# Zeroing of one half of the stacked query buffer in the first batch: which engine does it and when

A Trainium2 kernel in raw Bass, reviewed for correctness before it was run.

## The reference

~~~python
import numpy as np
import jax
import jax.numpy as jnp
def _softmax(x, axis=-1):
    return jax.nn.softmax(x, axis=axis)
def _gelu(x):
    return jax.nn.gelu(x, approximate=True)
def _silu(x):
    return jax.nn.silu(x)
def _sigmoid(x):
    return jax.nn.sigmoid(x)
def _layernorm(x, axis=-1, eps=1e-05):
    m = jnp.mean(x, axis=axis, keepdims=True)
    v = jnp.var(x, axis=axis, keepdims=True)
    return (x - m) / jnp.sqrt(v + eps)
def _scatter_add(tgt, idx, src, axis=0):
    return tgt.at[idx].add(src)
def _segment_sum(src, seg, n):
    return jax.ops.segment_sum(src, seg, n)
kernel_name = 'mk_xattn_ffn_d1_seqx_r4_8a5a5f'
def setup_inputs(seed: int=0):
    np.random.seed(seed)
    _w = jnp.asarray
    def _rec_inputs():
        import jax
        import jax.numpy as jnp
        _rk = jax.random.key(seed)
        x = -0.0002928 + 1 * jax.random.normal(jax.random.fold_in(_rk, 1), (8, 512, 256), jnp.float32)
        _lenS = 512 - jax.random.randint(jax.random.fold_in(_rk, 7), (8,), 0, max(1, 512 // 4) + 1, jnp.int32)
        _lenS2 = 512 - jax.random.randint(jax.random.fold_in(_rk, 8), (8,), 0, max(1, 512 // 4) + 1, jnp.int32)
        _ctx_1024P = jax.random.normal(jax.random.fold_in(_rk, 11), (8, 16, 256), jnp.float32)
        _ctx_1024c = jax.random.dirichlet(jax.random.fold_in(_rk, 511), 0.3 * jnp.ones((16,), jnp.float32), (8, 512))
        _ctx_1024t = jnp.einsum('bsk,bkd->bsd', _ctx_1024c, _ctx_1024P)
        _ctx_1024t = _ctx_1024t * jax.lax.rsqrt(jnp.mean(jnp.square(_ctx_1024t)) + 1e-12) * 0.953939
        ctx_1024 = -1.39393e-06 + 0.999914 * (_ctx_1024t + 0.3 * jax.random.normal(jax.random.fold_in(_rk, 611), (8, 512, 256), jnp.float32))
        return (x, ctx_1024)
    x, ctx_1024 = _rec_inputs()
    def _L0_xattn_setup():
        import jax, jax.numpy as jnp
        import numpy as np
        EPS_BACKEND = 1e-06
        NORM_EPS = 1e-06
        NUM_HEADS = 4
        def _mlstm_forward(q, k, v, ig_kernel, ig_bias, fg_kernel, fg_bias, outnorm_weight):
            B, S, E = q.shape
            NH = ig_bias.shape[0]
            DH = E // NH
            gate_input = jnp.concatenate([q, k, v], axis=-1)
            igate = gate_input @ ig_kernel + ig_bias
            fgate = gate_input @ fg_kernel + fg_bias
            qh = q.reshape(B, S, NH, DH).transpose(0, 2, 1, 3)
            kh = k.reshape(B, S, NH, DH).transpose(0, 2, 1, 3)
            vh = v.reshape(B, S, NH, DH).transpose(0, 2, 1, 3)
            ig = igate.transpose(0, 2, 1)
            fg = fgate.transpose(0, 2, 1)
            log_fg = jax.nn.log_sigmoid(fg)
            cums = jnp.concatenate([jnp.zeros((B, NH, 1), log_fg.dtype), jnp.cumsum(log_fg, axis=-1)], axis=-1)
            fg_mat = cums[..., :, None] - cums[..., None, :]
            mask = jnp.tril(jnp.ones((S + 1, S + 1), bool))
            fg_mat = jnp.where(mask, fg_mat, -jnp.inf)[..., 1:, 1:]
            log_D = fg_mat + ig[..., None, :]
            max_log_D = jnp.max(log_D, axis=-1, keepdims=True)
            D = jnp.exp(log_D - max_log_D)
            qk = jnp.einsum('bnsd,bntd->bnst', qh, kh) / jnp.sqrt(jnp.float32(DH))
            C = qk * D
            normalizer = jnp.maximum(jnp.abs(C.sum(-1, keepdims=True)), jnp.exp(-max_log_D))
            h = jnp.einsum('bnst,bntd->bnsd', C / (normalizer + EPS_BACKEND), vh)
            h = h.transpose(0, 2, 1, 3)
            mean = h.mean(-1, keepdims=True)
            var = h.var(-1, keepdims=True)
            hn = (h - mean) * jax.lax.rsqrt(var + NORM_EPS) * outnorm_weight
            return hn.reshape(B, S, E)
        key = jax.random.key(seed)
        ks = jax.random.split(key, 8)
        B, S, E, NH = (2, 512, 256, NUM_HEADS)
        DH = E // NH
        q = jax.random.normal(ks[0], (B, S, E), jnp.float32)
        k = jax.random.normal(ks[1], (B, S, E), jnp.float32)
        v = jax.random.normal(ks[2], (B, S, E), jnp.float32)
        ig_kernel = jax.random.normal(ks[3], (3 * E, NH), jnp.float32) * 0.02
        fg_kernel = jax.random.normal(ks[4], (3 * E, NH), jnp.float32) * 0.02
        ig_bias = jax.random.normal(ks[5], (NH,), jnp.float32) * 0.1
        fg_bias = jnp.linspace(3.0, 6.0, NH, dtype=jnp.float32)
        outnorm_weight = jnp.ones((NH, DH), jnp.float32)
        return {'q': q, 'k': k, 'v': v, 'ig_kernel': ig_kernel, 'ig_bias': ig_bias, 'fg_kernel': fg_kernel, 'fg_bias': fg_bias, 'outnorm_weight': outnorm_weight}
    _L0_xattn_all = _L0_xattn_setup()
    _L0_xattn_in = {k: v for k, v in _L0_xattn_all.items() if k in ('ig_kernel', 'ig_bias', 'fg_kernel', 'fg_bias', 'outnorm_weight')}
    del _L0_xattn_all
    def _L0_ffn_setup():
        import jax, jax.numpy as jnp
        import numpy as np
        B, S, D, H, M, E, K = (4, 256, 256, 16, 2, 8, 2)
        KD = D // H
        F = 2 * D
        EPS = 1e-06
        def _ln(x, g, b):
            m = jnp.mean(x, axis=-1, keepdims=True)
            v = jnp.mean(jnp.square(x - m), axis=-1, keepdims=True)
            return (x - m) * jax.lax.rsqrt(v + EPS) * g + b
        key = jax.random.key(seed)
        ks = jax.random.split(key, 12)
        r = lambda i, shape: jax.random.normal(ks[i], shape, jnp.float32) * 0.02
        return {'x': jax.random.normal(ks[0], (B, S, D), jnp.float32), 'ln1_g': jnp.ones((D,), jnp.float32), 'ln1_b': jnp.zeros((D,), jnp.float32), 'ln2_g': jnp.ones((D,), jnp.float32), 'ln2_b': jnp.zeros((D,), jnp.float32), 'mha_wq': r(1, (M, D, H, KD)), 'mha_bq': jnp.zeros((M, H, KD), jnp.float32), 'mha_wk': r(2, (M, D, H, KD)), 'mha_bk': jnp.zeros((M, H, KD), jnp.float32), 'mha_wv': r(3, (M, D, H, KD)), 'mha_bv': jnp.zeros((M, H, KD), jnp.float32), 'mha_wo': r(4, (M, H, KD, D)), 'mha_bo': jnp.zeros((M, D), jnp.float32), 'mha_rw': r(5, (D, M)), 'mha_rb': jnp.zeros((M,), jnp.float32), 'ffn_rw': r(6, (D, E)), 'ffn_rb': jnp.zeros((E,), jnp.float32), 'fw1': r(7, (E, D, F)), 'fw2': r(8, (E, F, D))}
    _L0_ffn_all = _L0_ffn_setup()
    _L0_ffn_in = {k: v for k, v in _L0_ffn_all.items() if k in ('ln1_g', 'ln1_b', 'ln2_g', 'ln2_b', 'mha_wq', 'mha_bq', 'mha_wk', 'mha_bk', 'mha_wv', 'mha_bv', 'mha_wo', 'mha_bo', 'mha_rw', 'mha_rb', 'ffn_rw', 'ffn_rb', 'fw1', 'fw2')}
    del _L0_ffn_all
    return {'x': x, 'ctx_1024': ctx_1024, 'L0_xattn_ig_kernel': _L0_xattn_in['ig_kernel'], 'L0_xattn_ig_bias': _L0_xattn_in['ig_bias'], 'L0_xattn_fg_kernel': _L0_xattn_in['fg_kernel'], 'L0_xattn_fg_bias': _L0_xattn_in['fg_bias'], 'L0_xattn_outnorm_weight': _L0_xattn_in['outnorm_weight'], 'L0_ffn_ln1_g': _L0_ffn_in['ln1_g'], 'L0_ffn_ln1_b': _L0_ffn_in['ln1_b'], 'L0_ffn_ln2_g': _L0_ffn_in['ln2_g'], 'L0_ffn_ln2_b': _L0_ffn_in['ln2_b'], 'L0_ffn_mha_wq': _L0_ffn_in['mha_wq'], 'L0_ffn_mha_bq': _L0_ffn_in['mha_bq'], 'L0_ffn_mha_wk': _L0_ffn_in['mha_wk'], 'L0_ffn_mha_bk': _L0_ffn_in['mha_bk'], 'L0_ffn_mha_wv': _L0_ffn_in['mha_wv'], 'L0_ffn_mha_bv': _L0_ffn_in['mha_bv'], 'L0_ffn_mha_wo': _L0_ffn_in['mha_wo'], 'L0_ffn_mha_bo': _L0_ffn_in['mha_bo'], 'L0_ffn_mha_rw': _L0_ffn_in['mha_rw'], 'L0_ffn_mha_rb': _L0_ffn_in['mha_rb'], 'L0_ffn_ffn_rw': _L0_ffn_in['ffn_rw'], 'L0_ffn_ffn_rb': _L0_ffn_in['ffn_rb'], 'L0_ffn_fw1': _L0_ffn_in['fw1'], 'L0_ffn_fw2': _L0_ffn_in['fw2']}
def reference(x, ctx_1024, L0_xattn_ig_kernel, L0_xattn_ig_bias, L0_xattn_fg_kernel, L0_xattn_fg_bias, L0_xattn_outnorm_weight, L0_ffn_ln1_g, L0_ffn_ln1_b, L0_ffn_ln2_g, L0_ffn_ln2_b, L0_ffn_mha_wq, L0_ffn_mha_bq, L0_ffn_mha_wk, L0_ffn_mha_bk, L0_ffn_mha_wv, L0_ffn_mha_bv, L0_ffn_mha_wo, L0_ffn_mha_bo, L0_ffn_mha_rw, L0_ffn_mha_rb, L0_ffn_ffn_rw, L0_ffn_ffn_rb, L0_ffn_fw1, L0_ffn_fw2):
    import jax
    import jax.numpy as jnp
    def _L0_xattn_ref(q, k, v, ig_kernel, ig_bias, fg_kernel, fg_bias, outnorm_weight):
        import jax, jax.numpy as jnp
        import numpy as np
        EPS_BACKEND = 1e-06
        NORM_EPS = 1e-06
        NUM_HEADS = 4
        def _mlstm_forward(q, k, v, ig_kernel, ig_bias, fg_kernel, fg_bias, outnorm_weight):
            B, S, E = q.shape
            NH = ig_bias.shape[0]
            DH = E // NH
            gate_input = jnp.concatenate([q, k, v], axis=-1)
            igate = gate_input @ ig_kernel + ig_bias
            fgate = gate_input @ fg_kernel + fg_bias
            qh = q.reshape(B, S, NH, DH).transpose(0, 2, 1, 3)
            kh = k.reshape(B, S, NH, DH).transpose(0, 2, 1, 3)
            vh = v.reshape(B, S, NH, DH).transpose(0, 2, 1, 3)
            ig = igate.transpose(0, 2, 1)
            fg = fgate.transpose(0, 2, 1)
            log_fg = jax.nn.log_sigmoid(fg)
            cums = jnp.concatenate([jnp.zeros((B, NH, 1), log_fg.dtype), jnp.cumsum(log_fg, axis=-1)], axis=-1)
            fg_mat = cums[..., :, None] - cums[..., None, :]
            mask = jnp.tril(jnp.ones((S + 1, S + 1), bool))
            fg_mat = jnp.where(mask, fg_mat, -jnp.inf)[..., 1:, 1:]
            log_D = fg_mat + ig[..., None, :]
            max_log_D = jnp.max(log_D, axis=-1, keepdims=True)
            D = jnp.exp(log_D - max_log_D)
            qk = jnp.einsum('bnsd,bntd->bnst', qh, kh) / jnp.sqrt(jnp.float32(DH))
            C = qk * D
            normalizer = jnp.maximum(jnp.abs(C.sum(-1, keepdims=True)), jnp.exp(-max_log_D))
            h = jnp.einsum('bnst,bntd->bnsd', C / (normalizer + EPS_BACKEND), vh)
            h = h.transpose(0, 2, 1, 3)
            mean = h.mean(-1, keepdims=True)
            var = h.var(-1, keepdims=True)
            hn = (h - mean) * jax.lax.rsqrt(var + NORM_EPS) * outnorm_weight
            return hn.reshape(B, S, E)
        return _mlstm_forward(q, k, v, ig_kernel, ig_bias, fg_kernel, fg_bias, outnorm_weight)
    def _L0_ffn_ref(x, ln1_g, ln1_b, ln2_g, ln2_b, mha_wq, mha_bq, mha_wk, mha_bk, mha_wv, mha_bv, mha_wo, mha_bo, mha_rw, mha_rb, ffn_rw, ffn_rb, fw1, fw2):
        import jax, jax.numpy as jnp
        import numpy as np
        B, S, D, H, M, E, K = (4, 256, 256, 16, 2, 8, 2)
        KD = D // H
        F = 2 * D
        EPS = 1e-06
        def _ln(x, g, b):
            m = jnp.mean(x, axis=-1, keepdims=True)
            v = jnp.mean(jnp.square(x - m), axis=-1, keepdims=True)
            return (x - m) * jax.lax.rsqrt(v + EPS) * g + b
        n1 = _ln(x, ln1_g, ln1_b)
        mha_probs = jax.nn.softmax(jnp.mean(n1, axis=1) @ mha_rw + mha_rb, axis=-1)
        q = jnp.einsum('btd,mdhk->mbhtk', n1, mha_wq) + mha_bq[:, None, :, None, :]
        kk = jnp.einsum('btd,mdhk->mbhtk', n1, mha_wk) + mha_bk[:, None, :, None, :]
        v = jnp.einsum('btd,mdhk->mbhtk', n1, mha_wv) + mha_bv[:, None, :, None, :]
        scores = jnp.einsum('mbhtk,mbhsk->mbhts', q, kk) / jnp.sqrt(jnp.float32(KD))
        attn = jax.nn.softmax(scores, axis=-1)
        ctx = jnp.einsum('mbhts,mbhsk->mbthk', attn, v)
        mha_out = jnp.einsum('mbthk,mhkd->mbtd', ctx, mha_wo) + mha_bo[:, None, None, :]
        x = x + jnp.einsum('mbtd,bm->btd', mha_out, mha_probs)
        n2 = _ln(x, ln2_g, ln2_b)
        ffn_probs = jax.nn.softmax(jnp.mean(n2, axis=1) @ ffn_rw + ffn_rb, axis=-1)
        topk_p, topk_i = jax.lax.top_k(ffn_probs, K)
        topk_p = topk_p / jnp.sum(topk_p, axis=-1, keepdims=True)
        sw1 = fw1[topk_i]
        sw2 = fw2[topk_i]
        h = jax.nn.gelu(jnp.einsum('btd,bkdf->bktf', n2, sw1), approximate=False)
        eo = jnp.einsum('bktf,bkfd->bktd', h, sw2)
        return x + jnp.einsum('bktd,bk->btd', eo, topk_p)
    x = x + _L0_xattn_ref(_layernorm(x, axis=-1), ctx_1024, ctx_1024, L0_xattn_ig_kernel, L0_xattn_ig_bias, L0_xattn_fg_kernel, L0_xattn_fg_bias, L0_xattn_outnorm_weight)
    x = x + _L0_ffn_ref(_layernorm(x, axis=-1), L0_ffn_ln1_g, L0_ffn_ln1_b, L0_ffn_ln2_g, L0_ffn_ln2_b, L0_ffn_mha_wq, L0_ffn_mha_bq, L0_ffn_mha_wk, L0_ffn_mha_bk, L0_ffn_mha_wv, L0_ffn_mha_bv, L0_ffn_mha_wo, L0_ffn_mha_bo, L0_ffn_mha_rw, L0_ffn_mha_rb, L0_ffn_ffn_rw, L0_ffn_ffn_rb, L0_ffn_fw1, L0_ffn_fw2)
    return x
_drawn_inputs = setup_inputs
def setup_inputs(seed=0):
    import zlib
    import numpy as np
    out = dict(_drawn_inputs(seed))
    spreads = {'L0_xattn_outnorm_weight': (1.0, 0.2),
     'L0_ffn_ln1_g': (1.0, 0.6),
     'L0_ffn_ln1_b': (0.0, 0.739),
     'L0_ffn_ln2_g': (1.0, 0.6),
     'L0_ffn_ln2_b': (0.0, 1.674),
     'L0_ffn_mha_bq': (0.0, 0.8),
     'L0_ffn_mha_bk': (0.0, 2.0),
     'L0_ffn_mha_bv': (0.0, 0.591),
     'L0_ffn_mha_bo': (0.0, 0.525),
     'L0_ffn_mha_rb': (0.0, 2.0),
     'L0_ffn_ffn_rb': (0.0, 0.763)}
    factors = {'L0_xattn_ig_bias': 64.0,
     'L0_ffn_mha_wq': 8.0,
     'L0_ffn_mha_wk': 8.0,
     'L0_ffn_mha_wv': 8.0,
     'L0_ffn_mha_wo': 4.731,
     'L0_ffn_mha_rw': 8.0,
     'L0_ffn_ffn_rw': 4.834,
     'L0_ffn_fw1': 2.711}
    for name, (base, spread) in spreads.items():
        noise = np.random.default_rng([zlib.crc32(name.encode()), seed]).standard_normal(out[name].shape)
        drawn = base * np.exp(spread * noise) if base else spread * noise
        out[name] = jnp.asarray(drawn.astype(out[name].dtype))
    for name, factor in factors.items():
        out[name] = (out[name] * factor).astype(out[name].dtype)
    return out
~~~

## The kernel before

This version passed the check below.

Parts that the change does not touch are left out, as marked.

~~~python
from collections import defaultdict
from contextlib import ExitStack
import numpy as np
import concourse.bass as bass
from concourse import mybir
F32 = mybir.dt.float32
BF16 = mybir.dt.bfloat16
U32 = mybir.dt.uint32
ALU = mybir.AluOpType
ACT = mybir.ActivationFunctionType
AX = mybir.AxisListType.X
P = 128
class Side:
    def __init__(self, pieces, slots):
        self.pieces, self.slots = pieces, slots
        self.due = next(pieces, None)
    def upto(self, slot):
        while self.due is not None and self.slots[self.due] <= slot:
            self.due = next(self.pieces, None)
    def rest(self):
        for _ in self.pieces:
            pass
# ... lines 23 to 70 left out
def build(nc, d, out):
    B, S, E = d["x"].shape
    NT = S // P
    KC = E // P
    NH = d["ig_bias"].shape[0]
    DH = E // NH
    NG = NH * NT
    M, _, H, KD = d["wq"].shape
    HC = P // KD
    NX = d["ffn_rb"].shape[0]
    FF = d["fw1"].shape[2]
    FC = FF // P
    TOPK = 2
    QUAD = 4
    NQ = M * H // QUAD
    TERMS_K = (0, 0, 1, 1, 0, 2)
    TERMS_Q = (0, 1, 0, 1, 2, 0)
    TERMS = (TERMS_K, TERMS_Q)
    HALF = P // 2
    MAIN = HALF // KD
    HALVES = (slice(0, HALF), slice(HALF, P))
    SPARE = (slice(2, HALF, HALF // 2), slice(HALF + 2, P, HALF // 2))
    PAIRS = QUAD // 2
    UNITS = PAIRS * NT
    HP = HC // 2
    VW = KD + 1
    EARLY = 8
    TILES = QUAD * NT
    ctx = ExitStack()
    with ctx:
        def sb(name, shape, dt=F32):
            return ctx.enter_context(nc.sbuf_tensor(name, shape, dt))
        def sem(name):
            return ctx.enter_context(nc.semaphore(name))
        psum = ctx.enter_context(nc.psum_tensor("psum", [P, 8, 512], F32))
# ... lines 106 to 108 left out
        GI = 32
# ... lines 110 to 142 left out
        AW = NH * (DH + 1)
# ... lines 144 to 160 left out
        kst = sb("kst", [P, 2, M * H // 2, S], BF16)
        qst = sb("qst", [P, 2, M * H // 2, S], BF16)
        vst = sb("vst", [P, NT, M * H, VW])
        lift = sb("lift", [P, 2])
# ... lines 165 to 170 left out
        CHOICE = 2 * 2 * 3 * HP * P
        chosen = prob[:].rearrange("p g j s -> p (g j s)").bitcast(BF16)[:, 0:CHOICE].rearrange(
            "p (w r j h k) -> p w r j h k", w=2, r=2, j=3, h=HP)
        ctxs = sb("ctxs", [P, S])
        wraw = ctxs[:, 0:6 * KC * NH].rearrange("p (c g h) -> p c g h", c=3 * KC, g=2)
# ... lines 176 to 225 left out
        G_dram = nc.dram_tensor("G_dram", (NH, S), F32, kind="Internal").ap()
        in_gates, in_weights, in_ctx, in_x = sem("in_gates"), sem("in_weights"), sem("in_ctx"), sem("in_x")
        consts, zeroed, ones, vec_setup = sem("consts"), sem("zeroed"), sem("ones"), sem("vec_setup")
        cleared = sem("cleared")
        shaped = sem("shaped")
        ones_in, choice_made, folded_q = sem("ones_in"), sem("choice_made"), sem("folded_q")
# ... lines 232 to 240 left out
        PIECES = [(m, w, c) for m in range(M) for c in range(KC) for w in range(2)]
# ... lines 242 to 255 left out
        VB = 7
# ... lines 257 to 260 left out
        SLOTS = NQ * TILES
        weights_in = 16 * (1 + 4 + 3 * M + 2 * M + M + M + 1 + 1 + 1 + 1 + 1)
        stack_loads = 16 * 2 * len(TERMS_K)
        CARRY, MADE = 9, 118
        VALUES, COPY, TURN = 0, 3, 7
        LATER, SENT = 1, 1
        FIRST = dict(
            PE_A=slots(-8, "kT0:4 kT1:0 qT0:0 qT1:0 gates:5 gsum:22 cols:20 cd0:4 cd1:2 st0:0 st1:0 st2 num0:0 num1:9 "
                           "num2:0 num3:23 n1T0 n1T1:2 p0 p1:7 p2:9 p3:14 pv0:11 pv1:0 logits"),
            PE_C={},
            PE_S=slots(-1, "p3:3 pv0:2 pv1 p4:3 p5:6 p6:6 p7:8 v0:14 v1"),
            DVE_A=slots(-8, "bn0:0 bn1:0 bn2:0 bn3:0 var:0 qn0:0 qn1:0 qn2:0 qn3:8 fa:8 lf:2 F:3 g G:2 M:7 cols:3 "
# ... lines 273 to 275 left out
            DVE_C={},
            DVE_S=slots(0, "s3:5 s4:7 s5:10 s6 s7"),
            ACT_A=slots(-8, "kT0:4 kT1:0 qT0:3 qT1:0 gpart grow1 grow0:6 fa:20 mask00:0 mask01 mask02:2 mask03 mask10:0 "
                            "mask11:0 mask12:0 mask13:0 mask20:0 mask21:0 mask22:2 mask23:0 mask30:6 mask31:3 mask32:0 "
                            "mask33 decexp:17 sq0:2 sq1:21 n1T0:0 n1T1:2 p0:2 p1:13 p2:11 p3:5 pv0:11 pv1:0 logits"),
            ACT_C={},
            ACT_S=slots(-1, "p3:3 pv0:2 pv1 p4:4 p5:5 p6:7 p7:7 v0:15 v1"),
            POOL_A=slots(-8, "pw:19 vcopy:12 mask0:0 mask1:0 mask2:0 mask3:0 vw:22 hw:0 hs:0 hn:10 x2:16 r1:24 r5:15 "
                             "s0:6 s1:0 s2:3 s3"),
            POOL_C={},
            POOL_S=slots(7, "s3:4 s4:0 s5:22 s6:6 s7"),
            SP_A=slots(-8, "ctx:0 x:14 gi:13 G:63 s0:13 s1:19 s2:4 s3"),
            SP_C={},
            SP_S=slots(0, "s3:17 s4 s5:24 s6:8 s7"),
            AHEAD="3103010200000310100120002002010211010011120000000100000012000200"
                  "0000010400000010010110101100301010000000010100020002010010000000")
        MIDDLE = dict(
            PE_A=slots(2, "kT0:5 kT1:2 qT0:0 qT1:2 gates:2 gsum:16 cols:15 cd0:3 cd1:2 st0:0 st1:0 st2:4 num0:6 num1:4 "
                          "num2:0 num3:19 n1T0:0 n1T1:2 p0:6 p1:3 p2:10 p3:0 pv0:24 pv1:0 logits"),
            PE_C=slots(-1, "cxT00:14 cxT01:0 cxT10:0 cxT11 wo0:0 wo1:4 wo2 wo3:22 mean:0 n2T0:6 n2T1:5 logits:6 hid00 "
                           "hid01:2 hid02:0 hid03:0 eo00:6 eo01:4 eo02:0 eo03:3 hid10 hid11:0 hid12:0 hid13 eo10:2 "
                           "eo11:7 eo12:10 eo13"),
            PE_S=slots(5, "p4 p5:16 p6:0 p7:16 v0:15 v1"),
            DVE_A=slots(1, "bn0:0 bn1:0 bn2:0 bn3 var qn0:0 qn1 qn2 qn3:8 fa lf:2 F:3 g G:2 M:7 cols gend:3 dec:11 "
# ... lines 300 to 302 left out
            DVE_C=slots(14, "wo0:0 wo1:4 wo2:2 wo3:2 bn0:4 bn1:0 bn2:0 bn3:4 var:7 n20:0 n21 n22:0 n23:9 mean:6 "
                            "logits:0 topk:9 acc00:9 acc01:0 acc02:0 acc03:5 acc10:2 acc11:8 acc12:9 acc13"),
            DVE_S=slots(5, "s4:3 s5:15 s6:3 s7"),
            ACT_A=slots(3, "kT0:4 kT1:2 qT0:0 qT1:2 gpart:2 grow1:0 grow0 fa:17 mask00:0 mask01:0 mask02:0 mask03 "
                           "mask10:0 mask11:4 mask12:3 mask13:0 mask20:0 mask21:0 mask22:0 mask23:0 mask30:0 mask31:0 "
                           "mask32 mask33:4 decexp:18 sq0:4 sq1:16 n1T0:0 n1T1 p0:7 p1:8 p2:5 p3:0 pv0:24 pv1:0 logits"),
            ACT_C=slots(-1, "cxT00:14 cxT01:0 cxT10:0 cxT11:28 n2T0:6 n2T1:5 logits:7 hid00:0 hid01:2 hid02:0 hid03:14 "
                            "hid10:0 hid11:0 hid12:0 hid13"),
            ACT_S=slots(6, "p4 p5:16 p6:0 p7:16 v0:14 v1"),
            POOL_A=slots(-1, "pw:9 vcopy:21 mask0 mask1:8 mask2:37 mask3:7 vw:5 hw:0 hs:3 hn:3 x2:23 r1:4 r5:7 s0:0 "
                             "s1:0 s2:0 s3"),
            POOL_C=slots(2, "acc0:13 r1"),
            POOL_S=slots(2, "s4:0 s5:16 s6:20 s7"),
            SP_A=slots(1, "ctx:2 x:11 gi:7 G:71 s0 s1:14 s2:10 s3"),
            SP_C=slots(57, "w10:2 w20:10 w11:2 w21:36 out"),
            SP_S=slots(11, "s4:9 s5:4 s6:39 s7"),
            AHEAD="2101000102001112020000201000100021010001200010000000000022020002"
                  "0200010022002100210100002201000210000000200101100101000010000000")
        LAST = dict(
            PE_A={},
            PE_C=slots(-1, "cxT00:4 cxT01:8 cxT10:0 cxT11:2 wo0 wo1 wo2:4 wo3:17 mean:11 n2T0:0 n2T1:2 logits:11 hid00 "
                           "hid01:2 hid02:0 hid03:0 eo00:3 eo01:3 eo02:5 eo03:5 hid10:52 hid11:0 hid12:0 hid13:2 eo10 "
                           "eo11:0 eo12:0 eo13"),
            PE_S=slots(4, "p4:2 p5:15 p6:0 p7:8 v0:5 v1"),
            DVE_A={},
            DVE_C=slots(14, "wo0:0 wo1 wo2:4 wo3:0 bn0:7 bn1:0 bn2:0 bn3:9 var:0 n20:0 n21:0 n22:0 n23:14 mean logits "
                            "topk:11 acc00:4 acc01:4 acc02:6 acc03:57 acc10 acc11:0 acc12:0 acc13"),
            DVE_S=slots(6, "s4:4 s5:10 s6:6 s7"),
            ACT_A={},
            ACT_C=slots(-1, "cxT00:4 cxT01:8 cxT10:0 cxT11:36 n2T0:0 n2T1:3 logits:11 hid00:0 hid01:2 hid02:0 hid03:16 "
                            "hid10:52 hid11:0 hid12:0 hid13"),
            ACT_S=slots(5, "p4 p5:14 p6:3 p7:6 v0:10 v1"),
            POOL_A={},
            POOL_C=slots(14, "acc0:36 r1"),
            POOL_S=slots(-1, "s4:0 s5:0 s6:29 s7"),
            SP_A={},
            SP_C=slots(48, "w10:2 w20:20 w11:61 w21:4 out"),
            SP_S=slots(-1, "s4:19 s5:18 s6:26 s7"),
            AHEAD="2100210000011112210120001002000022000000000101011001010000020020"
# ... lines 342 to 371 left out
        HEAD = defaultdict(lambda: -9, p0=-7, s0=-7, p1=-6, s1=-6, low=5, pick2=9, pick3=11, p2=TILES - 1, mean=TILES,
# ... lines 373 to 382 left out
        EARLY_MADE = 66
        EARLY_PE = dict(cxT00=82, cxT01=84, cxT10=112, wo0=114, wo1=115, wo2=116, wo3=117)
        EARLY_ACT = dict(cxT00=83, cxT01=85, cxT10=113)
        EARLY_DVE = dict(wo0=115, wo1=116, wo2=117, wo3=118)
        ENDING = defaultdict(lambda: 134, sums=128, columns=129, products=130, kept=130, stats=130, root=130, normed=131,
                             summed=131, mean=131, n2T0=131, n2T1=131, logits=132, topk=132, fetch=133, out=135)
        AFTER = 8
# ... lines 390 to 399 left out
        def parts_read(b, n):
            m, which, c = PIECES[n - 2]
            if b == 0 and n < 4:
                return uses["pick", which, 1, HP - 1].full, uses["pick", which, 1, HP - 1].n
            return loaded(which, m, c, b if n > 1 else b - 1)
        def over_head(v, n=NG):
# ... lines 406 to 410 left out
        def tensor_program(e):
# ... lines 412 to 439 left out
            def stage_a(b):
# ... lines 441 to 560 left out
                for n in range(len(PIECES) // M if b else 3):
                    if b == 0 and n == 2:
                        e.wait_ge(choice_made, 2)
                        pick_first()
                        for h in range(PAIRS, HP):
                            yield f"pick{h}"
                            for which in range(2):
# ... lines 568 to 762 left out
            def maximum(b, qq, j, t):
# ... lines 764 to 772 left out
                for par, u in enumerate([take("max", b, qq, j, t, par) for par in range(2)]):
                    own = HALVES[par]
                    e.matmul(psum[:, u.bank, :], qst[own, par, h // 2, t * P:(t + 1) * P],
                             kst[own, par, h // 2, :], start=True, stop=True).then_inc(u.full, 1)
            def max_rows(b, qq):
# ... lines 778 to 780 left out
            def score(b, qq, g, j):
# ... lines 782 to 784 left out
                for par in range(2):
                    u = take("score", b, qq, g, j + par)
                    h = qq * QUAD + j + par
                    e.matmul(psum[:, u.bank, :], kst[:, par, h // 2, g * P:(g + 1) * P], qst[:, par, h // 2, :], start=True,
                             stop=True).then_inc(u.full, 1)
            def values(b, qq, g):
# ... lines 791 to 867 left out
        def vector_program(e):
            def stage_a(b):
# ... lines 870 to 923 left out
                if b == 0:
                    e.memset(kst[HALVES[0], 1, HP:], 0.0).then_inc(ones, 1)
                yield "cols"
                u = uses["cols", b]
# ... lines 928 to 999 left out
                        i, part = c // 2, slice(c // 2 * NG // 2, (c // 2 + 1) * NG // 2)
                        yield f"m1{i}"
                        e.wait_ge(u.free, u.n)
                        e.tensor_reduce(hm[:, 0, part], numf[:, part, 0:DH], AX, ALU.add).then_inc(va.here(f"m1{i}", b), 1)
                        yield f"hc{i}"
                        e.wait_ge(*va.at(f"m1{i}", b))
                        e.scalar_tensor_tensor(out=numf[:, part, 0:DH], in0=hm[:, 0, part].unsqueeze(2).to_broadcast([P, NG // 2, DH]),
                                               scalar=-1.0 / DH, in1=numf[:, part, 0:DH], op0=ALU.mult, op1=ALU.add
                                               ).then_inc(va.here(f"hc{i}", b), 1)
                        if b == 0:
                            norm(b, part, i)
                    if b == 0 and c >= NT // 2:
                        half = c - NT // 2
                        square_sums(b, half)
                        variance(b, slice(half * NG // 2, (half + 1) * NG // 2), half, f"v1{half}")
                if b == 0:
                    gain_half(b)
                else:
                    yield "norm"
                    norm(b, slice(0, NG), "")
                    for i in range(2):
                        yield f"v{i}"
                        square_sums(b, i)
                    variance(b, slice(0, NG), "", "v11")
                yield "bn20"
                e.wait_ge(*pa.at("x2" if b else "x20", b))
                for t in range(NT):
                    if t:
                        yield f"bn2{t}"
                    if b == 0 and t == NT // 2:
                        move_biases(b)
                        add_half(b)
                    ins = e.bn_stats(sa.stats[:, t, :], xin[:, t, :])
                ins.then_inc(va.here("stat2", b), 1)
                yield "var2"
                e.wait_ge(*va.at("stat2", b))
                for t in range(NT):
                    ins = e.bn_aggr(sa.mv[:, t, :], sa.stats[:, t, :])
                ins.then_inc(va.here("aggr2", b), 1)
                e.wait_ge(*va.at("aggr2", b))
                e.tensor_scalar(sa.rstd[:, 0, :], sa.mv[:, :, 1], 1e-5, None, ALU.add).then_inc(va.here("r0", b), 1)
                e.tensor_scalar(sa.rstd[:, 2, :], sa.mv[:, :, 1], 1.0 + 1e-6, 1e-11, ALU.mult, ALU.add
                                ).then_inc(va.here("r4", b), 1)
                yield "n1q0"
                e.wait_ge(*pa.at("r6", b))
                for t in range(NT):
                    if t:
                        yield f"n1q{t}"
                    ins = e.tensor_scalar(qn[:, t, :], xin[:, t, :], sa.mv[:, t, 0:1], sa.rstd[:, 3, t:t + 1],
                                          ALU.subtract, ALU.mult)
                    if b == 0:
                        ins.then_inc(va.here(f"n1q{t}", b), 1)
                if b > 0:
                    ins.then_inc(va.here("n1q", b), 1)
                for n in range(len(PIECES) // M if b else 2):
                    yield f"s{n}"
                    residue(b, n)
                if b == 0:
                    e.memset(qst[HALVES[0], 1, HP:], 0.0).then_inc(cleared, 1)
                    u = uses["pick", 1, 0, 0]
                    e.wait_ge(u.full, u.n)
                    e.tensor_copy(qst[:, 0, 0, :], psum[:, u.bank, :]).then_inc(u.free, 1)
                yield "mean"
                for c in range(KC):
                    e.wait_ge(uses["n1T", b, c].free, uses["n1T", b, c].n)
                e.wait_ge(split_lo, b * len(PIECES) + (3 if b else 1))
                e.tensor_copy(mbc, sa.msum[:].unsqueeze(2).to_broadcast([P, KC, P])).then_inc(va.here("mbc", b), 1)
                yield "logits"
                u = uses["mlogits", b]
                e.wait_ge(u.full, u.n)
                e.wait_ge(in_weights, weights_in)
                e.tensor_tensor(mp[:], psum[:, u.bank, 0:M], rb[:], ALU.add).then_inc(u.free, 1)
                e.wait_ge(u.free, u.n)
                e.tensor_reduce(sa.sm[:, 0:1], mp[:], AX, ALU.max, negate=True).then_inc(va.here("p2", b), 1)
                yield "mexp"
                e.wait_ge(*aa.at("mexp", b))
                e.reciprocal(sa.sm[:, 2:3], sa.sm[:, 1:2]).then_inc(va.here("p6", b), 1)
                e.wait_ge(*va.at("p6", b))
                e.tensor_scalar(mp[:], mp[:], sa.sm[:, 2:3], None, ALU.mult).then_inc(va.here("mp", b), 1)
                if b == 0:
                    yield "s2"
                    residue(b, 2)
                    e.memset(qst[HALVES[1], 0, HP:], 0.0).then_inc(cleared, 1)
            def gate_weights():
                e.wait_ge(in_gates, 64)
                e.wait_ge(vec_setup, 2)
                for g, o in ((1, 0), (0, GI)):
                    e.tensor_tensor(wgate[:, 0:KC, o:o + NH], wraw[:, KC:2 * KC, g, :], wraw[:, 2 * KC:3 * KC, g, :], ALU.add
                                    ).then_inc(vec_setup, 1)
                    e.tensor_copy(wgate[:, KC:2 * KC, o:o + NH], wraw[:, 0:KC, g, :]).then_inc(vec_setup, 1)
            def gate_columns():
                e.memset(wparts[:], 0.0).then_inc(columns, 1)
                e.memset(wsum[:], 0.0).then_inc(columns, 1)
                e.wait_ge(columns, 2)
                for i, o in enumerate((0, GI)):
                    e.tensor_copy(wparts[:, :, i * NH:(i + 1) * NH], wgate[:, :, o:o + NH])
                    ins = e.tensor_reduce(wsum[:, o:o + NH], ident[:].rearrange("p (c r) -> p r c", c=NT)[:, i * NH:(i + 1) * NH],
                                          AX, ALU.add)
                    ins.then_inc(gate_setup, 1)
            def norm(b, part, tag):
                e.scalar_tensor_tensor(out=nrm[:, 0, part], in0=numf[:, part, DH], scalar=-1.0, in1=numf[:, part, DH],
                                       op0=ALU.mult, op1=ALU.max).then_inc(va.here(f"n0{tag}", b), 1)
                e.wait_ge(*va.at(f"n0{tag}", b))
                e.wait_ge(*va.at("floor", b))
                e.scalar_tensor_tensor(out=nrm[:, 0, part], in0=nrm[:, 0, part], scalar=1e-6,
                                       in1=dec[:, 3].rearrange("p c h -> p (c h)")[:, part], op0=ALU.add, op1=ALU.max
                                       ).then_inc(va.here(f"n1{tag}", b), 1)
                e.wait_ge(*va.at(f"n1{tag}", b))
                e.reciprocal(nrm[:, 1, part], nrm[:, 0, part]).then_inc(va.here(f"rn{tag}", b), 1)
                e.wait_ge(*va.at(f"rn{tag}", b))
                e.tensor_tensor(hm[:, 4, part], nrm[:, 1, part], nrm[:, 1, part], ALU.mult).then_inc(va.here(f"rn2{tag}", b), 1)
            def square_sums(b, i):
                part = slice(i * NG // 2, (i + 1) * NG // 2)
                e.wait_ge(*aa.at(f"sq{i}", b))
                e.tensor_reduce(hm[:, 1, part], hs[:, part], AX, ALU.add).then_inc(va.here(f"v1{i}", b), 1)
            def variance(b, part, tag, last):
                e.wait_ge(*va.at(last, b))
                e.wait_ge(*va.at(f"rn2{tag}", b))
                e.tensor_tensor(hm[:, 1, part], hm[:, 1, part], hm[:, 4, part], ALU.mult).then_inc(va.here(f"v2{tag}", b), 1)
                e.wait_ge(*va.at(f"v2{tag}", b))
                e.tensor_scalar(hm[:, 2, part], hm[:, 1, part], 1.0 / DH, 1e-6, ALU.mult, ALU.add
                                ).then_inc(va.here(f"v3{tag}", b), 1)
            def gain_half(b):
                e.wait_ge(*va.at("hc1", b))
                e.tensor_tensor(hw.rearrange("p c (h d) -> p c h d", h=NH)[:, NT // 2:NT], num[:, NT // 2:NT, :, 0:DH],
                                onw[:].rearrange("p (h d) -> p h d", h=NH).unsqueeze(1).to_broadcast([P, NT // 2, NH, DH]),
                                ALU.mult).then_inc(va.here("hw1", b), 1)
            def move_biases(b):
                w = uses["swap", b]
                e.wait_ge(w.full, w.n)
                e.tensor_copy(bks[:].rearrange("p m c -> p (m c)"), psum[:, w.bank, 0:M * KC]).then_inc(folded, 1)
                e.tensor_scalar(bqs[:].rearrange("p m c -> p (m c)"), psum[:, w.bank, M * KC:2 * M * KC], KD ** -0.5,
                                None, ALU.mult).then_inc(w.free, 1)
                w = uses["fold", b]
                e.wait_ge(w.full, w.n)
                e.tensor_tensor(bo[:].rearrange("p m n -> p (m n)"), bo[:].rearrange("p m n -> p (m n)"),
                                psum[:, w.bank, :], ALU.add).then_inc(w.free, 1)
            def add_half(b):
                part, tiles = slice(NG // 2, NG), slice(NT // 2, NT)
                e.wait_ge(*pa.at("hs1", b))
                e.wait_ge(*va.at("hw1", b))
                e.tensor_tensor(hwg[:, part], hwg[:, part], over_head(hm[:, 5, part], NG // 2), ALU.mult
                                ).then_inc(va.here("hn1", b), 1)
                e.wait_ge(*va.at("hn1", b))
                e.tensor_tensor(xbuf[:, 0, tiles], xbuf[:, 0, tiles], hw[:, tiles], ALU.add).then_inc(va.here("x21", b), 1)
                e.wait_ge(*va.at("x21", b))
            def residue(b, n):
                m, which, c = PIECES[n]
                q_, u = b * len(PIECES) + n, uses["proj", b, n]
                e.wait_ge(u.full, u.n)
                e.wait_ge(split_hi, q_ + 1)
                if q_ > 1:
                    e.wait_ge(split_lo, q_ - 1)
                e.scalar_tensor_tensor(out=resid[:, n % 2, :], in0=psum[:, u.bank, :],
                                       scalar=(bks, bqs)[which][:, m, c:c + 1], in1=parts[:, n % 2, 0, :], op0=ALU.add,
                                       op1=ALU.subtract).then_inc(u.free, 1)
            def second_half(b):
                if b == 0:
                    yield "s3"
                    residue(b, 3)
                for n in range(len(PIECES) // M, len(PIECES)):
                    yield f"s{n}"
                    residue(b, n)
            def stage_c(b):
                for t in range(NT):
# ... lines 1165 to 1321 left out
            e.memset(mrow[:], 1.0).then_inc(ones, 1)
            e.memset(kst[HALVES[1], 0, HP:], 0.0).then_inc(ones, 1)
            e.wait_ge(consts, 1)
            for par in range(2):
# ... lines 1326 to 1379 left out
        def scalar_program(e):
            def stage_a(b):
# ... lines 1382 to 1448 left out
                for n in range(len(PIECES) // M if b else 3):
                    if b == 0 and n == 2:
# ... lines 1451 to 1453 left out
                        for tile in [(1, 1, 0), (1, 0, 1), (1, 1, 1)]:
                            move_pick(*tile)
                        for h in range(PAIRS, HP):
                            for which in range(2):
                                for par in range(2):
# ... lines 1459 to 1470 left out
            def move_pick(which, par, h):
                u = uses["pick", which, par, h]
                e.wait_ge(u.full, u.n)
                if which:
                    e.activation(qst[:, par, h, :], psum[:, u.bank, :], ACT.Copy).then_inc(u.free, 1)
                else:
                    e.wait_ge(shaped, 2)
# ... lines 1478 to 1592 left out
                        for j in range(QUAD):
                            slot = (qq * NT + g) * QUAD + j
                            exponent(b, qq, g, j)
                            v.upto(slot)
                            c.upto(slot)
                            a.upto(slot)
                            w.upto(slot)
                            if g == COPY // QUAD and j == COPY % QUAD and b + qq > 0:
                                copy_context(*divmod(b * NQ + qq - 1, NQ))
                if ahead is None:
                    copy_context(B - 1, NQ - 1)
                if ahead is not None:
                    c.rest()
                    a.rest()
                else:
                    z = Side(ending(b), ENDING)
                    for slot in range(SLOTS, SLOTS + AFTER):
                        c.upto(slot)
                        z.upto(slot)
        @block.gpsimd
        def gpsimd_program(e):
            def power(out_, in_, n):
                return e.tensor_tensor(out_, in_, neghalf[:, 0:n], ALU.pow)
            def stage_a(b):
                xin = xbuf[:, b % 3]
                yield "pw"
                e.wait_ge(*va.at("var", b))
                power(sa.rstd[:, 1, :], sa.rstd[:, 0, :], NT).then_inc(pa.here("pw", b), 1)
                yield "vcopy"
                e.wait_ge(in_ctx, 16 * (b + 1))
                if b == 0:
                    e.wait_ge(*va.at("qn", b))
                e.tensor_copy(vaug[:, :, :, 0:DH], kin[:].rearrange("p t (h d) -> p t h d", h=NH)
                              ).then_inc(pa.here("vcopy", b), 1)
                if b == 0:
                    make_choice()
                    fold_weights()
                for h in range(NH):
                    yield f"mask{h}"
                    dview = cmat[:, h, :].rearrange("p (c s) -> p c s", c=NT)
                    if b == 0:
                        w = uses["G", b, h]
                        e.wait_ge(w.free, w.n)
                    else:
                        e.wait_ge(*aa.at(f"decay{h}", b))
                    e.affine_select(out=dview, in_=dview, compare_op=ALU.is_ge, fill=0.0, base=0,
                                    pattern=[[0, NT], [1, P]], channel_multiplier=-1).then_inc(pa.here(f"mask{h}", b), 1)
                    if b == 0 and h == 0:
                        for w in (uses["G", b, n] for n in range(1, NH)):
                            e.wait_ge(w.full, w.n)
                        weigh(b)
                if b == 0:
                    fold(wq, acc, KD ** -0.5).then_inc(folded_q, 1)
                yield "vw"
                if b > 0:
                    weigh(b)
                if b == 0:
                    first_half(b)
                else:
                    yield "hw"
                    e.wait_ge(*va.at("hc1", b))
                    gain(slice(0, NT)).then_inc(pa.here("hw", b), 1)
                    yield "hs"
                    spread(b, slice(0, NG), "")
                    yield "hn"
                    e.wait_ge(*pa.at("hs", b))
                    e.tensor_tensor(hh, hwg, over_head(hm[:, 5, :]), ALU.mult).then_inc(pa.here("hn", b), 1)
                    yield "x2"
                    e.wait_ge(*pa.at("hn", b))
                    e.tensor_tensor(xin, xin, hv, ALU.add).then_inc(pa.here("x2", b), 1)
                yield "r1"
                e.wait_ge(*va.at("r4", b))
                power(sa.rstd[:, 3, :], sa.rstd[:, 2, :], NT).then_inc(pa.here("r6", b), 1)
                yield "r5"
                e.wait_ge(*va.at("r0", b))
                power(sa.rstd[:, 1, :], sa.rstd[:, 0, :], NT).then_inc(pa.here("r1", b), 1)
                e.wait_ge(*pa.at("r1", b))
                e.tensor_copy(mk[:, b % 2, 0, :], sa.mv[:, :, 0])
                e.tensor_copy(mk[:, b % 2, 1, :], sa.rstd[:, 1, :]).then_inc(kept, 1)
                for n in range(len(PIECES) // M if b else 3):
                    yield f"s{n}"
                    middle_low(b, n)
            def weigh(b):
                e.wait_ge(*va.at("wsc", b))
                e.wait_ge(*pa.at("vcopy", b))
                e.tensor_tensor(vdec, vaug[:, 0:NT - 1],
                                dec[:, 1, 0:NT - 1, :].unsqueeze(3).to_broadcast([P, NT - 1, NH, DH + 1]), ALU.mult
                                ).then_inc(pa.here("vw", b), 1)
            def gain(tiles):
                n = tiles.stop - tiles.start
                return e.tensor_tensor(hw.rearrange("p c (h d) -> p c h d", h=NH)[:, tiles], num[:, tiles, :, 0:DH],
                                       onw[:].rearrange("p (h d) -> p h d", h=NH).unsqueeze(1).to_broadcast([P, n, NH, DH]),
                                       ALU.mult)
            def spread(b, part, tag):
                e.wait_ge(*va.at(f"v3{tag}", b))
                power(hm[:, 3, part], hm[:, 2, part], part.stop - part.start).then_inc(pa.here(f"pw3{tag}", b), 1)
                e.wait_ge(*pa.at(f"pw3{tag}", b))
                e.tensor_tensor(hm[:, 5, part], hm[:, 3, part], nrm[:, 1, part], ALU.mult).then_inc(pa.here(f"hs{tag}", b), 1)
            def first_half(b):
                part, tiles = slice(0, NG // 2), slice(0, NT // 2)
                e.wait_ge(*va.at("hc0", b))
                gain(tiles).then_inc(pa.here("hw0", b), 1)
                spread(b, part, 0)
                e.wait_ge(*pa.at("hs0", b))
                e.tensor_tensor(hwg[:, part], hwg[:, part], over_head(hm[:, 5, part], NG // 2), ALU.mult
                                ).then_inc(pa.here("hn0", b), 1)
                e.wait_ge(*pa.at("hn0", b))
                e.tensor_tensor(xbuf[:, 0, tiles], xbuf[:, 0, tiles], hw[:, tiles], ALU.add).then_inc(pa.here("x20", b), 1)
                spread(b, slice(NG // 2, NG), 1)
            def middle(b, n):
                q_, u = b * len(PIECES) + n, uses["proj", b, n]
                e.wait_ge(u.free, u.n)
                if q_ > 1:
                    e.wait_ge(*parts_read(b, n))
                e.tensor_copy(parts[:, n % 2, 1, :], resid[:, n % 2, :]).then_inc(split_mid, 1)
            def low_part(b, n):
                q_ = b * len(PIECES) + n
                e.wait_ge(split_mid, q_ + 1)
                e.tensor_tensor(parts[:, n % 2, 2, :], resid[:, n % 2, :], parts[:, n % 2, 1, :], ALU.subtract
                                ).then_inc(split_lo, 1)
            def middle_low(b, n):
                middle(b, n)
                low_part(b, n)
            def second_half(b):
                if b == 0:
                    yield "s3"
                    middle_low(b, 3)
                for n in range(len(PIECES) // M, len(PIECES)):
                    yield f"s{n}"
                    middle_low(b, n)
            def make_choice():
                e.wait_ge(choice_made, 1)
                ones_of = ident[:].rearrange("p (r k h) -> p h r k", r=2, k=KD)
                for which in range(2):
                    if which:
                        e.wait_ge(*va.at("a1", 0))
                    for par in range(2):
                        for k, j in enumerate(TERMS[which]):
                            base = HALF * (par if k < MAIN else 1 - par)
                            to = chosen[:, which, par, j, :, base + k % MAIN:base + HALF:MAIN]
                            ins = e.tensor_copy(to, ones_of[:, :, par, :])
                ins.then_inc(choice_made, 1)
            def fold(w_, raw, scale):
                for m in range(M):
                    for kc in range(KC):
                        v = raw[:].rearrange("p t n -> p (t n)").rearrange("p (a m n) -> p a m n", a=KC, m=M)[:, kc, m]
                        for par in range(2):
                            ins = e.tensor_scalar(w_[:, kc, m, :].rearrange("p (c r k h) -> p c r k h", c=KC, r=2, k=KD)[:, :, par],
                                                  v.rearrange("p (c h r k) -> p c r k h", c=KC, r=2, k=KD)[:, :, par],
                                                  scale, None, ALU.mult)
                return ins
            def fold_weights():
                e.wait_ge(in_weights, weights_in)
                fold(wk, x3, 1.0)
                e.tensor_scalar(rw[:], rw[:], 1.0 / S, None, ALU.mult)
                e.tensor_scalar(fr[:], fr[:], 1.0 / S, None, ALU.mult)
                e.tensor_scalar(ln2s[:], ln2[:, 1, :], float(S), None, ALU.mult)
                e.tensor_copy(swap.rearrange("p (r k h) -> p r k h", r=2, k=KD),
                              ident[:].rearrange("p (h r k) -> p r k h", r=2, k=KD))
                e.tensor_copy(bvs, bvT[:].unsqueeze(2).to_broadcast([P, M * KC, P])).then_inc(folded, 1)
            def make_x3(b):
                x_out = x3[:] if b < B - 1 else x3L
                e.wait_ge(mixed, 3 * (b + 1))
                e.wait_ge(kept, b + 1)
                if 0 < b < B - 1:
# ... lines 1758 to 1821 left out
        def sync_program(e):
            def load(signal, dst, src):
                e.dma_start(dst, src, allow_slow_non_contiguous=True).then_inc(signal, 16)
            def stack(b, n):
# ... lines 1826 to 1831 left out
                for j, made in enumerate((split_hi, split_mid, split_lo)):
                    e.wait_ge(made, q_ + 1)
                    for k in range(len(TERMS[which])):
                        if TERMS[which][k] == j:
                            for par in range(2):
                                base = HALF * (par if k < MAIN else 1 - par)
                                e.dma_start((kst, qst)[which][base + k % MAIN:base + HALF:MAIN, par, p0:p0 + HP, :],
                                            parts[HALVES[par], n % 2, j, :]).then_inc(stacked[which][m][c], 16)
            def load_ctx(b):
                if b == 1:
# ... lines 1842 to 1876 left out
            def second_half(b):
                if b == 0:
                    yield "s3"
                    e.wait_ge(cleared, 2)
                    stack(b, 3)
                for n in range(len(PIECES) // M, len(PIECES)):
                    yield f"s{n}"
                    stack(b, n)
            def send_rows(b, qq):
                u, q_ = uses["rows", b, qq], b * NQ + qq
                e.wait_ge(u.free, u.n)
                for par in range(2):
                    e.dma_start(qst[SPARE[1 - par], par, qq * PAIRS:(qq + 1) * PAIRS, :],
                                mrow[TILES * par:TILES * (par + 1), q_ % 2, :]).then_inc(rows_in[q_ % 2], 16)
            def stage_c(b):
# ... lines 1892 to 1964 left out
            for par in range(2):
                e.dma_start(kst[SPARE[1 - par], par, HP:, :], mrow[0:2, 0:1, :].to_broadcast([2, (M * H // 2 - HP) * S // P, P])
                            ).then_inc(ones_in, 16)
            until_maxima(a, first)
# ... lines 1969 to 1990 left out
_SHORT = {"x": "x", "ctx_1024": "ctx_1024"}
_PREFIXES = ("L0_xattn_", "L0_ffn_mha_", "L0_ffn_")
# ... lines 1993 to 1997 left out
def kernel(**inputs):
# ... lines 1999 to 2002 left out
    for name in inputs:
        a = np.ascontiguousarray(inputs[name])
        arrays[f"in_{name}"] = a
        d[_short(name)] = nc.dram_tensor(f"in_{name}", a.shape, mybir.dt.from_np(a.dtype), kind="ExternalInput").ap()
    shape = inputs["x"].shape
    out = nc.dram_tensor("out", shape, F32, kind="ExternalOutput").ap()
# ... lines 2009 to 2012 left out
~~~

## The change

The upper partitions of the query stack `qst` for parity 0, pair slots from `HP` on, must be zero before the sync engine lays the split query terms over them. The change takes this one-time clear off the Vector engine, where it stood after `residue(b, 2)` in batch 0. It gives the clear to GpSimd, between the second and third middle/low splits, where that engine would otherwise wait for the next residue. The clear still signals `cleared`, so the sync engine's wait before `stack(b, 3)` stays as it was.

~~~diff
--- before.py
+++ after.py
@@ -1078,9 +1078,8 @@
                 e.tensor_scalar(mp[:], mp[:], sa.sm[:, 2:3], None, ALU.mult).then_inc(va.here("mp", b), 1)
                 if b == 0:
                     yield "s2"
                     residue(b, 2)
-                    e.memset(qst[HALVES[1], 0, HP:], 0.0).then_inc(cleared, 1)
             def gate_weights():
                 e.wait_ge(in_gates, 64)
                 e.wait_ge(vec_setup, 2)
                 for g, o in ((1, 0), (0, GI)):
@@ -1671,8 +1670,10 @@
                 e.tensor_copy(mk[:, b % 2, 1, :], sa.rstd[:, 1, :]).then_inc(kept, 1)
                 for n in range(len(PIECES) // M if b else 3):
                     yield f"s{n}"
                     middle_low(b, n)
+                    if (b, n) == (0, 1):
+                        e.memset(qst[HALVES[1], 0, HP:], 0.0).then_inc(cleared, 1)
             def weigh(b):
                 e.wait_ge(*va.at("wsc", b))
                 e.wait_ge(*pa.at("vcopy", b))
                 e.tensor_tensor(vdec, vaug[:, 0:NT - 1],
~~~

## The check

The check is the build for the chip, then a run in the instruction-level simulator with its race detector on. The run must end, and the outputs must be finite and agree with the reference within bounds. The ways it can end:

A. it passes
B. a data race: two accesses to the same memory (SBUF, PSUM or DRAM) that nothing orders, a PSUM bank conflict among them
C. a semaphore race: a wait that different increments can meet, or an increment or clear that is not ordered with a wait and can change what the wait sees
D. deadlock or hang: instructions wait on each other for ever, whether the build finds the cycle, the simulator stops, or the run times out
E. NaN or inf turns up in an output or on the way
F. wrong values: finite, but they differ from the reference by more than the check allows
G. a read of memory that was never written or still holds another tile's data, or an access out of bounds
H. the build refuses the kernel: no space, an operand or instruction that the hardware rules do not allow, or a check of the builder such as low-precision accumulation
I. the chip stops the program with an error

## The review, before the run

**The region.** The shapes give `HP = 4` and `qst` as `[128, 2, 16, 512]` bf16. `qst[HALVES[1], 0, HP:]` is therefore partitions 64–127, parity 0, pair slots 4–15: 6144 contiguous bf16 elements per partition. The other clear, `qst[HALVES[0], 1, HP:]`, stays on Vector after `residue(0, 1)`. The two share no bytes.

**Other writers of the region.**
- The pick copies on Vector (`qst[:, 0, 0, :]`) and ScalarE (`qst[:, par, h, :]`) reach only slots below 4, so they may overlap the memset in time.
- `stack` writes query rows. In `PIECES`, n = 1 is (0, q, 0), which batch 0 fills by picks. The first query stack by DMA into slots 4 and up is n = 3.
- For parity 0, terms k = 4 and 5 land on rows 64::4 and 65::4, so rows 2 and 3 mod 4 really depend on the clear.
- Before `stack(b, 3)` the sync engine runs `e.wait_ge(cleared, 2)`. Pieces 4 to 7 follow it in the same in-order stream.
- `send_rows` writes `SPARE` rows 66 and 98. For slots 4 and up that means qq ≥ 2, whose row maxima need matmuls on stacks that already passed the wait.

**Readers.** `maximum` and `score` read `qst` for those heads only after the stacked loads. The chain is GpSimd memset, `cleared`, sync wait, DMA, `stacked`, TensorE wait. It has the same shape as before with a different first link.

**Earlier use of the bytes.** The late place of the old memset raises the question whether `qst` was scratch space early on. The visible views sit on `prob` (`chosen`) and `ctxs` (`wraw`), and none is built on `qst`. Even a one-time operand such as `swap` or `bvs` would be covered. `middle(0, 1)` waits on `uses["proj", 0, 1].free`, which `residue(0, 1)` raises. Vector reaches that residue only after `move_biases` has waited for both the `swap` and the `fold` matmuls.

**Semaphore count.** `cleared` gets one increment from Vector and one from GpSimd. The only wait shown is for 2, which is the total. Neither increment alone can meet it, and their order does not matter. A wait for 1 would now be ambiguous, but nothing needs one, since slots below `HP` are outside both clears. Totals over unordered increments are already used here: two DMAs raise `ones_in`.

**Trips.** The GpSimd loop is `range(len(PIECES) // M if b else 3)`, which gives n = 0, 1, 2 in batch 0. The condition `(b, n) == (0, 1)` holds exactly once, and later batches never clear the stack again.

**Deadlock.** The memset has no wait of its own. Before it, `middle_low(0, 1)` needs the second residue and its own `split_mid` value of 2. Neither depends on `cleared`. After it, `middle(0, 2)` waits on a pick that depends on TensorE and on splits already issued. The memset delays `split_mid` and `split_lo` for piece 2 by at most its own length and closes no cycle.

**What Vector loses.** After `residue(0, 2)` its next piece is `residue(0, 3)`, which writes the other half of `resid` and waits for `split_lo` ≥ 2. No reader relied on the removed memset as a gap.

**Build rules.** The output is SBUF, starts at partition 64, spans 64 partitions and is bf16 and contiguous. The Trainium skill's GPSIMD Engine Reference lists `memset` among that engine's operations, and PSUM is not involved. Each core clears its own 16 partitions, and no later GpSimd instruction shown reads them.

**Numerics.** The same zeros are in place before the same DMAs, so no value changes.

The place that deserves the least trust is `cleared`, now raised by two engines with nothing ordering them. The wait on the full total closes that doubt.

Chances: A 93%, B 2.5%, C 1.5%, D 1%, E 0.3%, F 0.5%, G 0.4%, H 0.6%, I 0.2%.

Forecast: A

## The result

The version failed with a data race.

~~~text
RaceCondition: Serialization hazard (Pool instruction with Q7 core 4 writing SBUF partitions 64-79 then Pool instruction with Q7 core 0 writing SBUF partitions 64-79): the earlier instruction is Pool instruction #81 and engine Pool is only synchronized with Pool instructions through #80 when the current instruction issues; two Q7 cores both reading, or both writing, the same 16 SBUF partitions at the same time can corrupt data and hang the Pool engine (seen on trn2 hardware). Make the Pool engine wait for the earlier instruction's completion before it issues the current one.
Earlier instruction:
I-18034 :  PL TensorTensor wait:S[split_mid]>=2 out=[dt.bfloat16@parts_set+2560:[[3072, 128], [1, 512]]] in=[dt.float32@resid_set+512:[[1024, 128], [1, 512]], dt.bfloat16@parts_set+2048:[[3072, 128], [1, 512]]] op=AluOpType.subtract  update:S[split_lo]++1
Current instruction:
I-18035 :  PL Memset out=[dt.bfloat16@qst_set+1050624:[[16384, 64], [1, 6144]]] mode=Const constant=0  update:S[cleared]++1
~~~

## The repair

A later version passed the same check. Against the failing version:

~~~diff
--- before.py
+++ after.py
@@ -1666,19 +1666,21 @@
                 e.wait_ge(*va.at("r0", b))
                 power(sa.rstd[:, 1, :], sa.rstd[:, 0, :], NT).then_inc(pa.here("r1", b), 1)
                 e.wait_ge(*pa.at("r1", b))
                 e.tensor_copy(mk[:, b % 2, 0, :], sa.mv[:, :, 0])
                 e.tensor_copy(mk[:, b % 2, 1, :], sa.rstd[:, 1, :]).then_inc(kept, 1)
                 for n in range(len(PIECES) // M if b else 3):
                     yield f"s{n}"
                     middle_low(b, n)
                     if (b, n) == (0, 1):
+                        e.wait_ge(split_lo, 2)
                         e.memset(qst[HALVES[1], 0, HP:], 0.0).then_inc(cleared, 1)
+                        e.wait_ge(cleared, 2)
             def weigh(b):
                 e.wait_ge(*va.at("wsc", b))
                 e.wait_ge(*pa.at("vcopy", b))
                 e.tensor_tensor(vdec, vaug[:, 0:NT - 1],
                                 dec[:, 1, 0:NT - 1, :].unsqueeze(3).to_broadcast([P, NT - 1, NH, DH + 1]), ALU.mult
                                 ).then_inc(pa.here("vw", b), 1)
             def gain(tiles):
                 n = tiles.stop - tiles.start
                 return e.tensor_tensor(hw.rearrange("p c (h d) -> p c h d", h=NH)[:, tiles], num[:, tiles, :, 0:DH],
~~~

## Why

**The two instructions.** The earlier instruction is the subtract in `low_part(0, 1)`. Its wait `S[split_mid]>=2` matches `e.wait_ge(split_mid, q_ + 1)` with `q_ = 1`. Its output offset of 2560 is 1·1536 + 2·512, which is `parts[:, n % 2, 2, :]` with n = 1. It covers 128 partitions starting at partition 0.

The later instruction is the moved `e.memset(qst[HALVES[1], 0, HP:], 0.0)`. Its offset of 1050624 is 64·16384 + 4·512, so it starts at partition 64, parity 0, slot 4. It covers 64 partitions with 6144 elements each.

**No byte is shared.** One instruction writes `parts` and the other writes `qst`. The hazard is that two Q7 cores write the same group of partitions. In the 128-partition subtract, core 4 handles partitions 64–79. The message gives the same partitions to core 0 in the memset, so the memset's cores are counted from its own start partition, 64.

Core 0 finishes its share of the subtract on partitions 0–15 and may go straight on to the memset on 64–79. Core 4 may still be writing 64–79 for the subtract.

**Nothing holds the memset back.** The subtract's wait on `split_mid` orders it after the `tensor_copy` in `middle(0, 1)`, which agrees with "only synchronized with Pool instructions through #80". The message itself names #81 as the earlier instruction; that #80 is that copy is inferred. The subtract raises `split_lo`, but no line makes GpSimd wait for it before the memset, and the printed memset carries no wait.

On the Vector engine the clear was not a Pool instruction, so this hazard did not exist there. Removing that line is not itself the fault.

**The repair, first line.** `e.wait_ge(split_lo, 2)` cures the reported pair. In batch 0, `low_part` raises `split_lo` once for n = 0 and once for n = 1, so the value 2 means that the subtract has completed on every core. This is real ordering, not a silenced check.

**The repair, second line.** `e.wait_ge(cleared, 2)` after the memset guards the opposite change of start. The next Pool instruction in this loop is the `tensor_copy` of `middle(0, 2)`, which writes `parts[:, 0, 1, :]` over all 128 partitions. Its core 4 would write 64–79 while core 0 could still be clearing them.

Its own waits are on `uses["proj", 0, 2].free` and on a `pick` semaphore from `parts_read`. Neither depends on the memset. The value must be 2 because the Vector memset also raises `cleared`, so a wait for 1 could be met by that engine alone.

**No cycle.** Vector's clear comes after `residue(0, 1)` with no wait in between, and `middle(0, 1)` has already waited for that residue. GpSimd therefore waits for something that does not need it. Both added lines concern the fault, and the repair contains nothing else.

**Not settled.** No run shows the first wait without the second, so a second report for the opposite pair is reasoned, not run. No output of the failing version is shown, so the evidence does not say whether any value went wrong. The time cost of the two waits is not shown either.

## On a chip

It can do harm on a chip: the tool message says that two Q7 cores writing the same 16 partitions at once can corrupt data and hang the Pool engine, "seen on trn2 hardware". The Trainium skill's GPSIMD Engine Reference supports the overlap, since a core starts the next Pool instruction as soon as its own share is done. Nothing shown says how often this pair would really collide.

## The review in hindsight

The step that went wrong is under build rules: "Each core clears its own 16 partitions, and no later GpSimd instruction shown reads them." It assumed that a core keeps the same partitions whatever the instruction's start. It then looked only at later reads, not at the Pool writes on either side. Earlier the review noted "The memset has no wait of its own" as a reason against deadlock, without asking what orders it after `low_part(0, 1)`.

The code showed two facts. `HALVES[1]` starts at partition 64, while the neighbouring `parts[:, n % 2, 2, :]` and `parts[:, n % 2, 1, :]` start at 0. Between the subtract's `.then_inc(split_lo, 1)` and the memset there is no wait. Together they call for an ordering check among the eight cores.

In fairness, that cores are counted from the start partition follows clearly only from the tool message, which puts core 0 on partitions 64–79. The GPSIMD page of the Trainium skill gives a fixed ownership in one place and "of every instruction" in another. It does say plainly that consecutive Pool instructions are no barrier between cores, and the review did not apply that to writes. The findings on the `cleared` count and the absence of a cycle stand.

## What to carry to other kernels

When work moves onto GpSimd, compare the start partition of each Pool instruction with those of the Pool instructions before and after it that no completion wait separates from it. If the start changes and the partition ranges overlap, the same partitions can go to different Q7 cores, and program order does not keep those cores apart, even when the tensors share no bytes. Put a wait on the earlier instruction's completion at both changes of start. Where another engine raises the same semaphore, wait for the total that cannot be reached without the Pool increment.
